# A change to a kernel

A Trainium2 kernel in raw Bass. Each change is traced through the code before it is run; then its result is given, and at the end why.

## The inputs

From the reference program:

~~~python
kernel_name = 'mk_adaln_attn_ffn_d1_seqx_r8_05dfe0'
~~~

The reference program's inputs, by name, type and shape:

~~~text
x: float32 [32, 128, 128]
cond_512: float32 [32, 64]
L0_cond_weight: float32 [128, 128]
L0_cond_bias: float32 [128]
L0_cond_affine_w: float32 [128, 64]
L0_cond_affine_b: float32 [128]
L0_attn_W_in: float32 [128, 128]
L0_attn_b_in: float32 [128]
L0_attn_W_out: float32 [128, 128]
L0_attn_b_out: float32 [128]
L0_attn_decay: float32 []
L0_attn_mix: float32 []
L0_cond2_k_aff_w: float32 [128, 64]
L0_cond2_k_aff_b: float32 [128]
L0_cond2_k_w: float32 [128, 128]
L0_cond2_k_b: float32 [128]
L0_cond2_o_aff_w: float32 [128, 64]
L0_cond2_o_aff_b: float32 [128]
L0_cond2_o_w: float32 [128, 128]
L0_cond2_o_b: float32 [128]
L0_ffn_gate_w: float32 [128, 8]
L0_ffn_w1: float32 [8, 128, 512]
L0_ffn_b1: float32 [8, 512]
L0_ffn_w2: float32 [8, 512, 128]
L0_ffn_b2: float32 [8, 128]
~~~

## The kernel

This version passes the check below. Parts that the changes do not touch are left out, as marked.

~~~python
from contextlib import ExitStack
import concourse.bass as bass
from concourse import mybir
F32 = mybir.dt.float32
U32 = mybir.dt.uint32
ALU = mybir.AluOpType
ACT = mybir.ActivationFunctionType
AX = mybir.AxisListType.X
P = 128
CLAMP = 256.0
EPS = 1e-8
def adaln_attn_ffn(
    nc, x, cond, cw, c_bias, c_affw, c_affb, w_in, b_in, w_out, b_out, decay, mix,
    k_affw, k_affb, k_w, k_b, o_affw, o_affb, o_w, o_b, gate_w, w1, b1, w2, b2, out,
):
    B, L, C = x.shape
    WD = cond.shape[1]
    NE, _, F = w1.shape
    H, D = 16, C // 16
    assert L == P and C == P and D == 8
    G = 4
    GT = G * L
    NG = B // G
    NO = H // 2 + 1
    WRAP = H // 2
    UW = WRAP + H
    NLO = 3
    KQ = 4
    NCH = H // KQ
    FK = F // P
    T = B * L
    CAP = T + P
    NS = (T + NE * (P - 1)) // P
    RW = 2 * C + 2
    CZ, CX, CWT, CID = 0, C, 2 * C, 2 * C + 1
    SKIP = 2 * T
    xg = x.rearrange("(g k) t c -> g t k c", k=G)
    out_rows = out.rearrange("b t c -> (b t) c")
    rows_dram = nc.dram_tensor("expert_rows", (NE * CAP + P, RW), F32, kind="Internal").ap()
    with ExitStack() as ctx:
        def sb(name, shape, dt=F32):
            return ctx.enter_context(nc.sbuf_tensor(name, shape, dt))
        def sem(name):
            return ctx.enter_context(nc.semaphore(name))
        bank = [ctx.enter_context(nc.psum_tensor(f"bank{i}", [P, 512], F32)) for i in range(6)]
        ps_e = ctx.enter_context(nc.psum_tensor("ps_e", [P, H, G, H], F32))
        ps_a, ps_b, ps_av, ps_c, ps_d, ps_l = bank
# ... lines 48 to 51 left out
        lower = sb("lower", [P, P])
        ones = sb("ones", [P, P])
# ... lines 54 to 60 left out
        matsT = sb("matsT", [P, 5, P])
# ... lines 62 to 65 left out
        vec = sb("vec", [P, 8])
        scal = sb("scal", [P, 4])
        decayt = sb("decayt", [P, L])
        mods = sb("mods", [P, 3, 2, B])
        styles, demod = mods[:, :, 0, :], mods[:, :, 1, :]
        mod_a = [sb(f"mod_a{p}", [P, 2, 2, G]) for p in range(2)]
# ... lines 72 to 78 left out
        gatew = sb("gatew", [P, NE])
# ... lines 80 to 83 left out
        x_in = [sb(f"x_in{p}", [P, G, C]) for p in range(2)]
        xT = sb("xT", [P, GT])
        xm = sb("xm", [P, GT])
        yaff = sb("yaff", [P, GT])
        ypad = sb("ypad", [P, G, L + 1])
        ymix = sb("ymix", [P, GT])
        inp = sb("inp", [P, GT])
        hT = sb("hT", [P, GT])
        stT = sb("stT", [P, GT])
        x2T = sb("x2T", [P, GT])
        x2tok = sb("x2tok", [P, B, C])
        x2s = sb("x2s", [P, GT])
        kxT = sb("kxT", [P, GT])
        kext = [sb(f"kext{p}", [P, G, 2 * C]) for p in range(2)]
        qk = sb("qk", [P, NO, G, C])
        U = sb("U", [P, NO, G, UW])
        mx = sb("mx", [P, 3, G * H])
        sc = sb("sc", [P, H, G, H])
        e3 = sb("e3", [P, KQ, G, H])
        esum = sb("esum", [P, G * H])
        rinv = sb("rinv", [P, G * H])
        av = [sb(f"av{c}", [P, KQ, GT]) for c in range(H // KQ)]
        att = sb("att", [P, GT])
        attT = sb("attT", [P, GT])
        zT = sb("zT", [P, GT])
        rows = [sb(f"rows{p}", [P, G, RW]) for p in range(2)]
        lmax = sb("lmax", [P, G])
        ld = sb("ld", [P, G, NE])
        le = sb("le", [P, G, NE])
        lsum = sb("lsum", [P, G])
# ... lines 114 to 116 left out
        onehot = sb("onehot", [P, G + 1, NE])
        rank = sb("rank", [P, G, NE])
        mine = sb("mine", [P, G, NE])
        posf = sb("posf", [P, G])
        pos = [sb(f"pos{p}", [P, G], U32) for p in range(2)]
        base = sb("base", [P, NE])
# ... lines 123 to 158 left out
        s_xT_ps = sem("xT_ps")
        s_xT_sb = sem("xT_sb")
        s_xm_sb = sem("xm_sb")
        s_y_ps = sem("y_ps")
        s_y_aff = sem("y_aff")
        s_y_clip = sem("y_clip")
        s_y_mix = sem("y_mix")
        s_inp_sb = sem("inp_sb")
        s_h_ps = sem("h_ps")
        s_h_sb = sem("h_sb")
        s_st_sb = sem("st_sb")
        s_o_ps = sem("o_ps")
        s_x2_sb = sem("x2_sb")
        s_x2t_ps = sem("x2t_ps")
        s_x2tok_sb = sem("x2tok_sb")
        s_x2s_sb = sem("x2s_sb")
        s_kx_ps = sem("kx_ps")
        s_kxT_sb = sem("kxT_sb")
        s_kt_ps = sem("kt_ps")
        s_kext_sb = sem("kext_sb")
        s_qk_sb = sem("qk_sb")
        s_qkhi_sb = sem("qkhi_sb")
        s_ulo_sb = sem("ulo_sb")
        s_mod_a = sem("mod_a")
        s_mod_c = sem("mod_c")
        s_e3_sb = sem("e3_sb")
        s_av3_sb = sem("av3_sb")
        s_u_sb = sem("u_sb")
        s_u_wrap = sem("u_wrap")
        s_m_part = sem("m_part")
        s_m_sb = sem("m_sb")
        s_sc_sb = sem("sc_sb")
        s_e_sb = sem("e_sb")
        s_esum_sb = sem("esum_sb")
        s_rinv_sb = sem("rinv_sb")
        s_av_sb = sem("av_sb")
        s_av_ps = sem("av_ps")
        s_att_sb = sem("att_sb")
        s_at_ps = sem("at_ps")
        s_attT_sb = sem("attT_sb")
        s_z_ps = sem("z_ps")
        s_zT_sb = sem("zT_sb")
        s_zt_ps = sem("zt_ps")
        s_z_rows = sem("z_rows")
        s_lg_ps = sem("lg_ps")
        s_lmax_sb = sem("lmax_sb")
        s_ld_sb = sem("ld_sb")
        s_le_sb = sem("le_sb")
        s_lsum_sb = sem("lsum_sb")
# ... lines 208 to 210 left out
        s_oh_sb = sem("oh_sb")
        s_rank_ps = sem("rank_ps")
        s_rank_sb = sem("rank_sb")
        s_mine_sb = sem("mine_sb")
        s_posf_sb = sem("posf_sb")
        s_pos_sb = sem("pos_sb")
        s_rows_free = sem("rows_free")
        s_base_sb = sem("base_sb")
# ... lines 219 to 239 left out
        def due(n):
            return not isinstance(n, int) or n > 0
        def tiles(ap):
            return ap.rearrange("p (k t) -> p k t", k=G)
        def per_batch(table):
            return table.unsqueeze(2).to_broadcast([P, G, L])
# ... lines 246 to 251 left out
        def run_steps(eng, step):
            step(0, 0, True, True, False, False)
            step(1, 1, True, True, True, False)
            with eng.Fori(0, (NG - 4) // 2) as i:
                for u in range(2):
                    step(i * 2 + (2 + u), u, True, True, True, True)
            step(NG - 2, 0, True, True, True, True)
            step(NG - 1, 1, False, True, True, True)
            step(NG, 0, False, False, True, True)
            step(NG + 1, 1, False, False, False, True)
# ... lines 262 to 319 left out
        def _(gp):
# ... lines 321 to 340 left out
            def products(dst, o0, o1, kx):
                n = o1 - o0
                q = bass.AP(tensor=kx, offset=0, ap=[[G * 2 * C, P], [0, n], [2 * C, G], [1, C]])
                qo = bass.AP(tensor=kx, offset=o0 * D, ap=[[G * 2 * C, P], [D, n], [2 * C, G], [1, C]])
                return gp.tensor_tensor(dst, q, qo, ALU.mult)
            def modulations(g, u):
                gp.tensor_copy(mod_a[u][:, :, :, :], mods[:, 0:2, :, bass.ds(g * G, G)]).then_inc(s_mod_a, 1)
            modulations(0, 0)
            def step(s, u, do_h, do_a, do_b, do_c, do_d):
                ga, gb, gc, gd = s, s - 1, s - 2, s - 3
                if do_h:
                    modulations(s + 1, 1 - u)
                if do_c:
                    gp.tensor_copy(mod_c[u][:, :, :], mods[:, 2, :, bass.ds(gc * G, G)]).then_inc(s_mod_c, 1)
                if do_d:
                    gp.wait_ge(s_x2_rows, gd + 1)
                    gp.wait_ge(s_z_rows, gd + 1)
                    gp.wait_ge(s_pos_sb, gd + 1)
                    gp.nop(nofuse=True)
                    for k in range(G):
                        gp.indirect_dma_start(rows_dram[:, :], bass.IndirectOffsetOnAxis(ap=pos[1 - u][:, k:k + 1], axis=0),
                                              rows[1 - u][:, k, :], None).then_inc(scat[1 - u], 16)
                if do_a:
                    gp.wait_ge(s_x2_sb, ga + 1)
                    gp.tensor_tensor(tiles(x2s[:, :]), tiles(x2T[:, :]), per_batch(mod_a[u][:, 1, 0, :]), ALU.mult).then_inc(s_x2s_sb, 1)
                if do_b:
                    c = NCH - 1
                    kx = kext[1 - u]
                    gp.wait_ge(s_e3_sb, gb + 1)
                    if due(gb * NCH - 1):
                        gp.wait_ge(s_av_ps, gb * NCH - 1)
                    ec = e3[:, :, :, :].rearrange("p o k h -> p (o k h)").unsqueeze(2).to_broadcast([P, KQ * G * H, D])
                    vo = bass.AP(tensor=kx, offset=c * KQ * D, ap=[[G * 2 * C, P], [D, KQ], [2 * C, G], [1, C]])
                    gp.tensor_tensor(av[c][:, :, :].rearrange("p o (kh d) -> p (o kh) d", d=D), ec, vo, ALU.mult).then_inc(s_av3_sb, 1)
                if do_d:
                    gp.wait_ge(scat[1 - u], (gd + u + 1) * (8 * G))
                    gp.nop(nofuse=True)
                    gp.sem_inc(s_rows_free, 1)
                if do_a:
                    gp.wait_ge(s_kext_sb, ga + 1)
                    if due(ga):
                        gp.wait_ge(s_u_sb, ga)
                    products(qk[:, NLO:NO, :, :], NLO, NO, kext[u]).then_inc(s_qkhi_sb, 1)
            step(0, 0, True, True, False, False, False)
            step(1, 1, True, True, True, False, False)
            step(2, 0, True, True, True, True, False)
            with gp.Fori(0, (NG - 4) // 2) as i:
                step(i * 2 + 3, 1, True, True, True, True, True)
                step(i * 2 + 4, 0, True, True, True, True, True)
            step(NG - 1, 1, False, True, True, True, True)
            step(NG, 0, False, False, True, True, True)
            step(NG + 1, 1, False, False, False, True, True)
            step(NG + 2, 0, False, False, False, False, True)
            def send(i, u, n):
                gp.wait_ge(s_orow_sb, i + 1)
                gp.wait_ge(s_oid_sb, i + 1)
                gp.nop(nofuse=True)
                gp.indirect_dma_start(out_rows, bass.IndirectOffsetOnAxis(ap=oid[u][:, 0:1], axis=0), orow[u], None,
                                      bounds_check=T - 1, oob_is_err=False).then_inc(o_out[u], 16)
            with gp.Fori(0, NS // 3) as i:
                for u in range(3):
# ... lines 402 to 405 left out
        def _(pe):
            mm = nc.tensor.matmul
            def transpose4(dst, src):
                for k in range(G):
                    last = nc.tensor.transpose(dst[:, k * P:(k + 1) * P], src(k), ident[:, :])
                return last
# ... lines 412 to 424 left out
            for j in range(3):
                last = mm(ps_l[:, j * B:(j + 1) * B], sqT[:, j, :], styles2[:, j, :], start=True, stop=True)
            last.then_inc(s_dem_ps, 1)
            pe.wait_ge(s_gate_ld, 16)
            def value_sums(g, c):
                if c == NCH - 1:
                    pe.wait_ge(s_av3_sb, g + 1)
                else:
                    pe.wait_ge(s_av_sb, g * (NCH - 1) + (c + 1))
                if c == 0 and due(g):
                    pe.wait_ge(s_att_sb, g)
                for o in range(KQ):
                    last = mm(ps_av[:, :], ident[:, :], av[c][:, o, :], start=c == 0 and o == 0, stop=c == NCH - 2 and o == KQ - 1)
                last.then_inc(s_av_ps, 1)
            def head_turn(g, u):
                pe.wait_ge(x_ld[u], (g - u) * 8 + 16)
                if due(g):
                    pe.wait_ge(s_kext_sb, g)
                transpose4(ps_a, lambda k: x_in[u][:, k, :]).then_inc(s_xT_ps, 1)
            def head_product(g):
                pe.wait_ge(s_xm_sb, g + 1)
                mm(ps_b[:, :], matsT[:, 0, :], xm[:, :], start=True, stop=True).then_inc(s_y_ps, 1)
            head_turn(0, 0)
            head_product(0)
            def step(s, u, do_h, do_a, do_b, do_c):
                ga, gb, gc = s, s - 1, s - 2
                if do_a:
                    pe.wait_ge(s_inp_sb, ga + 1)
                    mm(ps_a[:, :], matsT[:, 1, :], inp[:, :], start=True, stop=True).then_inc(s_h_ps, 1)
                if do_c:
                    pe.wait_ge(s_att_sb, gc + 1)
                    transpose4(ps_c, lambda k: att[:, k * P:(k + 1) * P]).then_inc(s_at_ps, 1)
                if do_a:
                    pe.wait_ge(s_st_sb, ga + 1)
                    mm(ps_b[:, :], matsT[:, 2, :], stT[:, :], start=True, stop=True).then_inc(s_o_ps, 1)
                if do_c:
                    pe.wait_ge(s_attT_sb, gc + 1)
                    mm(ps_d[:, :], matsT[:, 4, :], attT[:, :], start=True, stop=True).then_inc(s_z_ps, 1)
                if do_a:
                    pe.wait_ge(s_x2_sb, ga + 1)
                    transpose4(ps_a, lambda k: x2T[:, k * P:(k + 1) * P]).then_inc(s_x2t_ps, 1)
                    pe.wait_ge(s_x2s_sb, ga + 1)
                    mm(ps_b[:, :], matsT[:, 3, :], x2s[:, :], start=True, stop=True).then_inc(s_kx_ps, 1)
                if do_c:
                    pe.wait_ge(s_zT_sb, gc + 1)
                    for k in range(G):
                        last = mm(ps_l[:, k * NE:(k + 1) * NE], zT[:, k * P:(k + 1) * P], gatew[:, :], start=True, stop=True)
                    last.then_inc(s_lg_ps, 1)
                    transpose4(ps_c, lambda k: zT[:, k * P:(k + 1) * P]).then_inc(s_zt_ps, 1)
                if do_b:
                    value_sums(gb, 0)
                if do_a:
                    pe.wait_ge(s_kxT_sb, ga + 1)
                    transpose4(ps_a, lambda k: kxT[:, k * P:(k + 1) * P]).then_inc(s_kt_ps, 1)
                if do_c:
                    pe.wait_ge(s_oh_sb, gc + 1)
                    oh = onehot[:, :, :].rearrange("p k e -> p (k e)")
                    mm(ps_l[:, 64:64 + (G + 1) * NE], lower[:, :], oh, start=True, stop=False)
                    for k in range(1, G + 1):
                        last = mm(ps_l[:, 64 + k * NE:64 + (G + 1) * NE], ones[:, :], oh[:, 0:(G + 1 - k) * NE], start=False, stop=k == G)
                    last.then_inc(s_rank_ps, 1)
                if do_h:
                    head_turn(s + 1, 1 - u)
                if do_b:
                    value_sums(gb, 1)
                if do_h:
                    head_product(s + 1)
                if do_b:
                    value_sums(gb, 3)
                    value_sums(gb, 2)
# ... lines 495 to 523 left out
            def down_expert(q, u):
                return table_entry(0, q * 3 + u, mybir.EngineType.PE, NE - 1)
# ... lines 526 to 555 left out
        def _(act):
# ... lines 557 to 577 left out
            def affine4(dst, src, scales, bias):
                for k in range(G):
                    last = a(dst[:, k * P:(k + 1) * P], src[:, k * P:(k + 1) * P], ACT.Identity,
                             scale=scales[:, k:k + 1], bias=bias)
                return last
            act.preload_act_table(ACT.Exp)
            act.wait_ge(s_setup_done, 1)
            def head_copies(g, u):
                act.wait_ge(s_mod_a, g + 1)
                act.wait_ge(s_xT_ps, g + 1)
                affine4(xm, ps_a, mod_a[u][:, 0, 0, :], 0.0).then_inc(s_xm_sb, 1)
                if due(g):
                    act.wait_ge(s_x2_sb, g)
                a(xT[:, :], ps_a[:, :], ACT.Copy).then_inc(s_xT_sb, 1)
            def head_demod(g, u):
                act.wait_ge(s_y_ps, g + 1)
                affine4(yaff, ps_b, mod_a[u][:, 0, 1, :], vec[:, 3:4]).then_inc(s_y_aff, 1)
            head_copies(0, 0)
            head_demod(0, 0)
            def step(s, u, do_h, do_a, do_b, do_c):
                ga, gb, gc = s, s - 1, s - 2
                if do_a:
                    act.wait_ge(s_y_clip, ga + 1)
                    a(tiles(ymix[:, :]), ypad[:, :, 1:L + 1], ACT.Copy, scale=scal[:, 1:2]).then_inc(s_y_mix, 1)
                if do_c:
                    act.wait_ge(s_rows_free, gc + 1)
                    a(rows[u][:, :, CX:CX + C], x2tok[:, bass.ds(gc * G, G), :], ACT.Copy)
                    a(rows[u][:, :, CID:CID + 1], tokid[:, bass.ds(gc * G, G)].unsqueeze(2), ACT.Copy).then_inc(s_x2_rows, 1)
                if do_a:
                    act.wait_ge(s_h_ps, ga + 1)
                    a(hT[:, :], ps_a[:, :], ACT.Relu, bias=vec[:, 4:5]).then_inc(s_h_sb, 1)
                if do_c:
                    act.wait_ge(s_mod_c, gc + 1)
                    act.wait_ge(s_at_ps, gc + 1)
                    affine4(attT, ps_c, mod_c[u][:, 0, :], 0.0).then_inc(s_attT_sb, 1)
                if do_b:
                    act.wait_ge(s_sc_sb, gb + 1)
                    a(ps_e[:, :, :, :], sc[:, :, :, :], ACT.Exp, scale=float(D) ** -0.5).then_inc(s_e_sb, 1)
                    a(e3[:, :, :, :], sc[:, H - KQ:H, :, :], ACT.Exp, scale=float(D) ** -0.5).then_inc(s_e3_sb, 1)
                if do_c:
                    act.wait_ge(s_z_ps, gc + 1)
                    affine4(zT, ps_d, mod_c[u][:, 1, :], vec[:, 7:8]).then_inc(s_zT_sb, 1)
                if do_a:
                    act.wait_ge(s_x2t_ps, ga + 1)
                    a(x2tok[:, bass.ds(ga * G, G), :], tiles(ps_a[:, :]), ACT.Copy).then_inc(s_x2tok_sb, 1)
                    act.wait_ge(s_kx_ps, ga + 1)
                    affine4(kxT, ps_b, mod_a[u][:, 1, 1, :], vec[:, 6:7]).then_inc(s_kxT_sb, 1)
                if do_c:
                    act.wait_ge(s_zt_ps, gc + 1)
                    a(rows[u][:, :, CZ:CZ + C], tiles(ps_c[:, :]), ACT.Copy).then_inc(s_z_rows, 1)
                    act.wait_ge(s_ld_sb, gc + 1)
                    a(le[:, :, :], ld[:, :, :], ACT.Exp).then_inc(s_le_sb, 1)
                if do_a:
                    act.wait_ge(s_kt_ps, ga + 1)
                    for r in range(2):
                        last = a(kext[u][:, :, r * C:(r + 1) * C], tiles(ps_a[:, :]), ACT.Copy)
                    last.then_inc(s_kext_sb, 1)
                if do_h:
                    head_copies(s + 1, 1 - u)
                    head_demod(s + 1, 1 - u)
            run_steps(act, step)
            def z_copy(q, u):
                act.wait_ge(s_zt2_ps, q * 3 + (u + 1))
                a(zt[u][:, :], ps_z, ACT.Copy).then_inc(s_zt2_sb, 1)
            def gelu(q, u):
                act.wait_ge(s_hb_sb, q * 3 + (u + 1))
                a(hg[u], hb[u], ACT.Gelu).then_inc(s_hg_sb, 1)
# ... lines 645 to 674 left out
        def _(dve):
# ... lines 676 to 699 left out
            tt(demod, inv[:, :, :], newt[:, :, :], ALU.mult).then_inc(s_setup_done, 1)
            def shifted(o1):
                return bass.AP(tensor=U, offset=o1 * G * UW + WRAP - o1,
                               ap=[[NO * G * UW, P], [G * UW - 1, H - NO], [UW, G], [1, H]])
            def heads(ap):
                return ap.rearrange("p (k h) -> p k h", k=G)
            def step(s, u, do_h, do_a, do_b, do_c):
                ga, gb, gc = s, s - 1, s - 2
                kx = kext[1 - u]
                if do_b:
                    dve.wait_ge(s_kext_sb, gb + 1)
                    q = bass.AP(tensor=kx, offset=0, ap=[[G * 2 * C, P], [0, NLO], [2 * C, G], [1, C]])
                    qo = bass.AP(tensor=kx, offset=0, ap=[[G * 2 * C, P], [D, NLO], [2 * C, G], [1, C]])
                    tt(qk[:, 0:NLO, :, :], q, qo, ALU.mult).then_inc(s_qk_sb, 1)
                    dve.wait_ge(s_qk_sb, gb + 1)
                    v.reduce_sum(U[:, 0:NLO, :, WRAP:UW], qk[:, 0:NLO, :, :].rearrange("p o k (h d) -> p (o k) h d", d=D), AX).then_inc(s_ulo_sb, 1)
                if do_a:
                    dve.wait_ge(s_y_aff, ga + 1)
                    ts(ypad[:, :, 1:L + 1], tiles(yaff[:, :]), CLAMP, -CLAMP, ALU.min, ALU.max).then_inc(s_y_clip, 1)
                if do_b:
                    dve.wait_ge(s_qkhi_sb, gb + 1)
                    v.reduce_sum(U[:, NLO:NO, :, WRAP:UW], qk[:, NLO:NO, :, :].rearrange("p o k (h d) -> p (o k) h d", d=D), AX).then_inc(s_u_sb, 1)
                if do_a:
                    dve.wait_ge(s_y_mix, ga + 1)
                    v.scalar_tensor_tensor(tiles(inp[:, :]), ypad[:, :, 0:L], scal[:, 2:3], tiles(ymix[:, :]),
                                           ALU.mult, ALU.add).then_inc(s_inp_sb, 1)
                if do_c:
                    dve.wait_ge(s_av_ps, (gc + 1) * NCH)
                    dve.wait_ge(s_rinv_sb, gc + 1)
                    tt(att[:, :].rearrange("p (h d) -> p h d", d=D), ps_av[:, :].rearrange("p (h d) -> p h d", d=D),
                       rinv[:, :].unsqueeze(2).to_broadcast([P, G * H, D]), ALU.mult).then_inc(s_att_sb, 1)
                if do_b:
                    dve.wait_ge(s_u_sb, gb + 1)
                    v.tensor_copy(U[:, 1:WRAP, :, 0:WRAP], U[:, 1:WRAP, :, H:UW]).then_inc(s_u_wrap, 1)
                    v.reduce_max(heads(mx[:, 0, :]), U[:, :, :, WRAP:UW].rearrange("p o k h -> p k h o"), AX)
                    dve.wait_ge(s_u_wrap, gb + 1)
                    v.reduce_max(heads(mx[:, 1, :]), shifted(1).rearrange("p o k h -> p k h o"), AX).then_inc(s_m_part, 1)
                    dve.wait_ge(s_m_part, gb + 1)
                    tt(mx[:, 2, :], mx[:, 0, :], mx[:, 1, :], ALU.max).then_inc(s_m_sb, 1)
                if do_a:
                    dve.wait_ge(s_h_sb, ga + 1)
                    for k in range(G):
                        last = v.tensor_tensor_scan(stT[:, k * L:(k + 1) * L], decayt[:, :], hT[:, k * L:(k + 1) * L], 0.0,
                                                    ALU.mult, ALU.add)
                    last.then_inc(s_st_sb, 1)
                if do_b:
                    dve.wait_ge(s_m_sb, gb + 1)
                    if due(gb):
                        dve.wait_ge(s_e3_sb, gb)
                    m = heads(mx[:, 2, :]).unsqueeze(1)
                    tt(sc[:, 0:NO, :, :], U[:, :, :, WRAP:UW], m.to_broadcast([P, NO, G, H]), ALU.subtract)
                    tt(sc[:, NO:H, :, :][:, ::-1, :, :], shifted(1), m.to_broadcast([P, H - NO, G, H]), ALU.subtract).then_inc(s_sc_sb, 1)
                if do_a:
                    dve.wait_ge(s_o_ps, ga + 1)
                    v.scalar_tensor_tensor(x2T[:, :], ps_b[:, :], vec[:, 5:6], xT[:, :], ALU.add, ALU.add).then_inc(s_x2_sb, 1)
                def value_products(c):
                    back = (3, 2, 0)[c]
                    if due(gb * NCH - back):
                        dve.wait_ge(s_av_ps, gb * NCH - back)
                    ec = ps_e[:, c * KQ:(c + 1) * KQ, :, :].rearrange("p o k h -> p (o k h)").unsqueeze(2).to_broadcast([P, KQ * G * H, D])
                    vo = bass.AP(tensor=kx, offset=c * KQ * D, ap=[[G * 2 * C, P], [D, KQ], [2 * C, G], [1, C]])
                    tt(av[c][:, :, :].rearrange("p o (kh d) -> p (o kh) d", d=D), ec, vo, ALU.mult).then_inc(s_av_sb, 1)
                if do_b:
                    dve.wait_ge(s_e_sb, gb + 1)
                    value_products(0)
                    v.reduce_sum(heads(esum[:, :]), ps_e[:, :, :, :].rearrange("p o k h -> p k h o"), AX).then_inc(s_esum_sb, 1)
                if do_c:
                    dve.wait_ge(s_lg_ps, gc + 1)
                    lg = ps_l[:, 0:G * NE].rearrange("p (k e) -> p k e", k=G)
                    v.reduce_max(lmax[:, :], lg, AX).then_inc(s_lmax_sb, 1)
                    dve.wait_ge(s_lmax_sb, gc + 1)
                    tt(ld[:, :, :], lg, lmax[:, :].unsqueeze(2).to_broadcast([P, G, NE]), ALU.subtract).then_inc(s_ld_sb, 1)
                    dve.wait_ge(s_ld_sb, gc + 1)
                    ts(hit[:, :, :], ld[:, :, :], 0.0, -float(2 * NE), ALU.is_equal, ALU.mult).then_inc(s_hit_sb, 1)
                    dve.wait_ge(s_hit_sb, gc + 1)
                    tt(score[:, :, :], hit[:, :, :], iota_e[:, :, :], ALU.add).then_inc(s_score_sb, 1)
                    dve.wait_ge(s_score_sb, gc + 1)
                    v.tensor_reduce(smin[:, :], score[:, :, :], AX, ALU.min).then_inc(s_smin_sb, 1)
                    dve.wait_ge(s_smin_sb, gc + 1)
                    tt(onehot[:, 0:G, :], score[:, :, :], smin[:, :].unsqueeze(2).to_broadcast([P, G, NE]), ALU.is_equal).then_inc(s_oh_sb, 1)
                if do_b:
                    value_products(1)
                    dve.wait_ge(s_esum_sb, gb + 1)
                    v.reciprocal(rinv[:, :], esum[:, :]).then_inc(s_rinv_sb, 1)
                    value_products(2)
                if do_c:
                    dve.wait_ge(s_le_sb, gc + 1)
                    v.reduce_sum(lsum[:, :], le[:, :, :], AX).then_inc(s_lsum_sb, 1)
                    dve.wait_ge(s_rank_ps, gc + 1)
                    rk = ps_l[:, 64:64 + G * NE].rearrange("p (k e) -> p k e", k=G)
                    dve.wait_ge(s_base_sb, gc + 1)
                    tt(rank[:, :, :], rk, base[:, :].unsqueeze(1).to_broadcast([P, G, NE]), ALU.add).then_inc(s_rank_sb, 1)
                    dve.wait_ge(s_rank_sb, gc + 1)
                    tt(mine[:, :, :], rank[:, :, :], onehot[:, 0:G, :], ALU.mult).then_inc(s_mine_sb, 1)
                    tt(base[:, :], base[:, :], ps_l[:, 64 + G * NE:64 + (G + 1) * NE], ALU.add).then_inc(s_base_sb, 1)
                    dve.wait_ge(s_mine_sb, gc + 1)
                    v.reduce_sum(posf[:, :], mine[:, :, :], AX).then_inc(s_posf_sb, 1)
                    dve.wait_ge(s_lsum_sb, gc + 1)
                    dve.wait_ge(s_rows_free, gc + 1)
                    v.reciprocal(rows[u][:, :, CWT:CWT + 1], lsum[:, :].unsqueeze(2))
                    dve.wait_ge(s_posf_sb, gc + 1)
                    v.tensor_copy(pos[u][:, :], posf[:, :]).then_inc(s_pos_sb, 1)
            run_steps(dve, step)
            dve.wait_ge(s_base_sb, NG + 1)
            v.tensor_copy(tail_row[:, :], base[:, :]).then_inc(s_tail_row, 1)
            then(tt(cnt[:, :], base[:, :], ecap[:, :], ALU.subtract))
            then(tt(more[:, :, :], cnt[:, :].unsqueeze(2).to_broadcast([P, NE, B]), iota_k[:, :, :], ALU.is_gt))
# ... lines 807 to 853 left out
_INS = ['x', 'cond_512', 'L0_cond_weight', 'L0_cond_bias', 'L0_cond_affine_w', 'L0_cond_affine_b', 'L0_attn_W_in',
# ... lines 855 to 857 left out
def kernel(**inputs):
# ... lines 859 to 863 left out
    for name in _INS:
# ... lines 865 to 867 left out
        args.append(nc.dram_tensor(f"in_{name}_dram", a.shape, mybir.dt.from_np(a.dtype), kind="ExternalInput").ap())
    shape = tuple(inputs['x'].shape)
    args.append(nc.dram_tensor("out_0_dram", shape, mybir.dt.float32, kind="ExternalOutput").ap())
# ... lines 871 to 874 left out
~~~

## The check

Each version is built for the chip and then run in the instruction-level simulator with its race detector on. The run must end, and the outputs must be finite and agree with the reference within bounds. A version can fail by a data race, a semaphore race, a deadlock, NaN or inf, wrong values, a read of memory that it has not written, or a refusal by the build. The simulator fills memory that was never written with NaN and refuses most reads of bytes that still belong to an earlier tile.

## Change 1, to the kernel above

~~~diff
--- before.py
+++ after.py
@@ -250,15 +250,16 @@
             return nc.values_load(tail_row[0:1, ex:ex + 1], engines=(engine,), min_val=ex * CAP, max_val=ex * CAP + T,
                                   skip_runtime_bounds_check_because="an expert has no more rows than there are tokens")
         def run_steps(eng, step):
-            step(0, 0, True, True, False, False)
-            step(1, 1, True, True, True, False)
+            step(0, 0, True, True, False, False, False)
+            step(1, 1, True, True, True, False, False)
+            step(2, 0, True, True, True, True, False)
             with eng.Fori(0, (NG - 4) // 2) as i:
-                for u in range(2):
-                    step(i * 2 + (2 + u), u, True, True, True, True)
-            step(NG - 2, 0, True, True, True, True)
-            step(NG - 1, 1, False, True, True, True)
-            step(NG, 0, False, False, True, True)
-            step(NG + 1, 1, False, False, False, True)
+                step(i * 2 + 3, 1, True, True, True, True, True)
+                step(i * 2 + 4, 0, True, True, True, True, True)
+            step(NG - 1, 1, False, True, True, True, True)
+            step(NG, 0, False, False, True, True, True)
+            step(NG + 1, 1, False, False, False, True, True)
+            step(NG + 2, 0, False, False, False, False, True)
         block = ctx.enter_context(nc.Block())
         @block.sync
         def _(sp):
@@ -352,6 +353,9 @@
                     modulations(s + 1, 1 - u)
                 if do_c:
                     gp.tensor_copy(mod_c[u][:, :, :], mods[:, 2, :, bass.ds(gc * G, G)]).then_inc(s_mod_c, 1)
+                if do_a:
+                    gp.wait_ge(s_x2_sb, ga + 1)
+                    gp.tensor_tensor(tiles(x2s[:, :]), tiles(x2T[:, :]), per_batch(mod_a[u][:, 1, 0, :]), ALU.mult).then_inc(s_x2s_sb, 1)
                 if do_d:
                     gp.wait_ge(s_x2_rows, gd + 1)
                     gp.wait_ge(s_z_rows, gd + 1)
@@ -360,9 +364,6 @@
                     for k in range(G):
                         gp.indirect_dma_start(rows_dram[:, :], bass.IndirectOffsetOnAxis(ap=pos[1 - u][:, k:k + 1], axis=0),
                                               rows[1 - u][:, k, :], None).then_inc(scat[1 - u], 16)
-                if do_a:
-                    gp.wait_ge(s_x2_sb, ga + 1)
-                    gp.tensor_tensor(tiles(x2s[:, :]), tiles(x2T[:, :]), per_batch(mod_a[u][:, 1, 0, :]), ALU.mult).then_inc(s_x2s_sb, 1)
                 if do_b:
                     c = NCH - 1
                     kx = kext[1 - u]
@@ -381,16 +382,7 @@
                     if due(ga):
                         gp.wait_ge(s_u_sb, ga)
                     products(qk[:, NLO:NO, :, :], NLO, NO, kext[u]).then_inc(s_qkhi_sb, 1)
-            step(0, 0, True, True, False, False, False)
-            step(1, 1, True, True, True, False, False)
-            step(2, 0, True, True, True, True, False)
-            with gp.Fori(0, (NG - 4) // 2) as i:
-                step(i * 2 + 3, 1, True, True, True, True, True)
-                step(i * 2 + 4, 0, True, True, True, True, True)
-            step(NG - 1, 1, False, True, True, True, True)
-            step(NG, 0, False, False, True, True, True)
-            step(NG + 1, 1, False, False, False, True, True)
-            step(NG + 2, 0, False, False, False, False, True)
+            run_steps(gp, step)
             def send(i, u, n):
                 gp.wait_ge(s_orow_sb, i + 1)
                 gp.wait_ge(s_oid_sb, i + 1)
@@ -426,72 +418,81 @@
                 last = mm(ps_l[:, j * B:(j + 1) * B], sqT[:, j, :], styles2[:, j, :], start=True, stop=True)
             last.then_inc(s_dem_ps, 1)
             pe.wait_ge(s_gate_ld, 16)
-            def value_sums(g, c):
+            def value_sums(g, c, offsets=range(KQ)):
                 if c == NCH - 1:
                     pe.wait_ge(s_av3_sb, g + 1)
                 else:
                     pe.wait_ge(s_av_sb, g * (NCH - 1) + (c + 1))
                 if c == 0 and due(g):
                     pe.wait_ge(s_att_sb, g)
-                for o in range(KQ):
+                for o in offsets:
                     last = mm(ps_av[:, :], ident[:, :], av[c][:, o, :], start=c == 0 and o == 0, stop=c == NCH - 2 and o == KQ - 1)
-                last.then_inc(s_av_ps, 1)
+                if o == KQ - 1:
+                    last.then_inc(s_av_ps, 1)
             def head_turn(g, u):
                 pe.wait_ge(x_ld[u], (g - u) * 8 + 16)
-                if due(g):
-                    pe.wait_ge(s_kext_sb, g)
-                transpose4(ps_a, lambda k: x_in[u][:, k, :]).then_inc(s_xT_ps, 1)
+                transpose4(ps_d, lambda k: x_in[u][:, k, :]).then_inc(s_xT_ps, 1)
             def head_product(g):
                 pe.wait_ge(s_xm_sb, g + 1)
                 mm(ps_b[:, :], matsT[:, 0, :], xm[:, :], start=True, stop=True).then_inc(s_y_ps, 1)
             head_turn(0, 0)
             head_product(0)
-            def step(s, u, do_h, do_a, do_b, do_c):
-                ga, gb, gc = s, s - 1, s - 2
+            def step(s, u, do_h, do_a, do_b, do_c, do_d):
+                ga, gb, gc, gd = s, s - 1, s - 2, s - 3
                 if do_a:
                     pe.wait_ge(s_inp_sb, ga + 1)
+                    if due(ga):
+                        pe.wait_ge(s_kext_sb, ga)
                     mm(ps_a[:, :], matsT[:, 1, :], inp[:, :], start=True, stop=True).then_inc(s_h_ps, 1)
-                if do_c:
-                    pe.wait_ge(s_att_sb, gc + 1)
-                    transpose4(ps_c, lambda k: att[:, k * P:(k + 1) * P]).then_inc(s_at_ps, 1)
-                if do_a:
-                    pe.wait_ge(s_st_sb, ga + 1)
-                    mm(ps_b[:, :], matsT[:, 2, :], stT[:, :], start=True, stop=True).then_inc(s_o_ps, 1)
-                if do_c:
-                    pe.wait_ge(s_attT_sb, gc + 1)
-                    mm(ps_d[:, :], matsT[:, 4, :], attT[:, :], start=True, stop=True).then_inc(s_z_ps, 1)
-                if do_a:
-                    pe.wait_ge(s_x2_sb, ga + 1)
-                    transpose4(ps_a, lambda k: x2T[:, k * P:(k + 1) * P]).then_inc(s_x2t_ps, 1)
-                    pe.wait_ge(s_x2s_sb, ga + 1)
-                    mm(ps_b[:, :], matsT[:, 3, :], x2s[:, :], start=True, stop=True).then_inc(s_kx_ps, 1)
-                if do_c:
-                    pe.wait_ge(s_zT_sb, gc + 1)
-                    for k in range(G):
-                        last = mm(ps_l[:, k * NE:(k + 1) * NE], zT[:, k * P:(k + 1) * P], gatew[:, :], start=True, stop=True)
-                    last.then_inc(s_lg_ps, 1)
-                    transpose4(ps_c, lambda k: zT[:, k * P:(k + 1) * P]).then_inc(s_zt_ps, 1)
-                if do_b:
-                    value_sums(gb, 0)
-                if do_a:
-                    pe.wait_ge(s_kxT_sb, ga + 1)
-                    transpose4(ps_a, lambda k: kxT[:, k * P:(k + 1) * P]).then_inc(s_kt_ps, 1)
-                if do_c:
-                    pe.wait_ge(s_oh_sb, gc + 1)
+                if do_d:
+                    pe.wait_ge(s_oh_sb, gd + 1)
                     oh = onehot[:, :, :].rearrange("p k e -> p (k e)")
                     mm(ps_l[:, 64:64 + (G + 1) * NE], lower[:, :], oh, start=True, stop=False)
                     for k in range(1, G + 1):
                         last = mm(ps_l[:, 64 + k * NE:64 + (G + 1) * NE], ones[:, :], oh[:, 0:(G + 1 - k) * NE], start=False, stop=k == G)
                     last.then_inc(s_rank_ps, 1)
+                if do_c:
+                    value_sums(gc, 2, range(0, KQ // 2))
+                if do_a:
+                    pe.wait_ge(s_st_sb, ga + 1)
+                    mm(ps_b[:, :], matsT[:, 2, :], stT[:, :], start=True, stop=True).then_inc(s_o_ps, 1)
+                if do_c:
+                    value_sums(gc, 2, range(KQ // 2, KQ))
+                if do_a:
+                    pe.wait_ge(s_x2_sb, ga + 1)
+                    transpose4(ps_a, lambda k: x2T[:, k * P:(k + 1) * P]).then_inc(s_x2t_ps, 1)
                 if do_h:
                     head_turn(s + 1, 1 - u)
-                if do_b:
-                    value_sums(gb, 1)
+                if do_a:
+                    pe.wait_ge(s_x2s_sb, ga + 1)
+                    mm(ps_b[:, :], matsT[:, 3, :], x2s[:, :], start=True, stop=True).then_inc(s_kx_ps, 1)
+                if do_c:
+                    pe.wait_ge(s_att_sb, gc + 1)
+                    if due(gc):
+                        pe.wait_ge(s_z_rows, gc)
+                    transpose4(ps_c, lambda k: att[:, k * P:(k + 1) * P]).then_inc(s_at_ps, 1)
+                if do_a:
+                    pe.wait_ge(s_kxT_sb, ga + 1)
+                    transpose4(ps_a, lambda k: kxT[:, k * P:(k + 1) * P]).then_inc(s_kt_ps, 1)
                 if do_h:
                     head_product(s + 1)
                 if do_b:
+                    value_sums(gb, 0)
+                if do_c:
+                    pe.wait_ge(s_attT_sb, gc + 1)
+                    mm(ps_d[:, :], matsT[:, 4, :], attT[:, :], start=True, stop=True).then_inc(s_z_ps, 1)
+                if do_b:
+                    value_sums(gb, 1)
+                if do_c:
+                    pe.wait_ge(s_zT_sb, gc + 1)
+                    if due(gc):
+                        pe.wait_ge(s_base_sb, gc + 1)
+                    for k in range(G):
+                        last = mm(ps_l[:, k * NE:(k + 1) * NE], zT[:, k * P:(k + 1) * P], gatew[:, :], start=True, stop=True)
+                    last.then_inc(s_lg_ps, 1)
+                    transpose4(ps_c, lambda k: zT[:, k * P:(k + 1) * P]).then_inc(s_zt_ps, 1)
+                if do_b:
                     value_sums(gb, 3)
-                    value_sums(gb, 2)
             run_steps(pe, step)
             pe.wait_ge(s_tab_sb, 1)
             pe.wait_ge(s_exp_ld, 64)
@@ -585,56 +586,56 @@
             def head_copies(g, u):
                 act.wait_ge(s_mod_a, g + 1)
                 act.wait_ge(s_xT_ps, g + 1)
-                affine4(xm, ps_a, mod_a[u][:, 0, 0, :], 0.0).then_inc(s_xm_sb, 1)
+                affine4(xm, ps_d, mod_a[u][:, 0, 0, :], 0.0).then_inc(s_xm_sb, 1)
                 if due(g):
                     act.wait_ge(s_x2_sb, g)
-                a(xT[:, :], ps_a[:, :], ACT.Copy).then_inc(s_xT_sb, 1)
+                a(xT[:, :], ps_d[:, :], ACT.Copy).then_inc(s_xT_sb, 1)
             def head_demod(g, u):
                 act.wait_ge(s_y_ps, g + 1)
                 affine4(yaff, ps_b, mod_a[u][:, 0, 1, :], vec[:, 3:4]).then_inc(s_y_aff, 1)
             head_copies(0, 0)
             head_demod(0, 0)
-            def step(s, u, do_h, do_a, do_b, do_c):
+            def step(s, u, do_h, do_a, do_b, do_c, do_d):
                 ga, gb, gc = s, s - 1, s - 2
                 if do_a:
                     act.wait_ge(s_y_clip, ga + 1)
                     a(tiles(ymix[:, :]), ypad[:, :, 1:L + 1], ACT.Copy, scale=scal[:, 1:2]).then_inc(s_y_mix, 1)
+                    act.wait_ge(s_h_ps, ga + 1)
+                    a(hT[:, :], ps_a[:, :], ACT.Relu, bias=vec[:, 4:5]).then_inc(s_h_sb, 1)
                 if do_c:
                     act.wait_ge(s_rows_free, gc + 1)
                     a(rows[u][:, :, CX:CX + C], x2tok[:, bass.ds(gc * G, G), :], ACT.Copy)
                     a(rows[u][:, :, CID:CID + 1], tokid[:, bass.ds(gc * G, G)].unsqueeze(2), ACT.Copy).then_inc(s_x2_rows, 1)
                 if do_a:
-                    act.wait_ge(s_h_ps, ga + 1)
-                    a(hT[:, :], ps_a[:, :], ACT.Relu, bias=vec[:, 4:5]).then_inc(s_h_sb, 1)
+                    act.wait_ge(s_x2t_ps, ga + 1)
+                    a(x2tok[:, bass.ds(ga * G, G), :], tiles(ps_a[:, :]), ACT.Copy).then_inc(s_x2tok_sb, 1)
+                if do_b:
+                    act.wait_ge(s_sc_sb, gb + 1)
+                    a(ps_e[:, :, :, :], sc[:, :, :, :], ACT.Exp, scale=float(D) ** -0.5).then_inc(s_e_sb, 1)
+                    a(e3[:, :, :, :], sc[:, H - KQ:H, :, :], ACT.Exp, scale=float(D) ** -0.5).then_inc(s_e3_sb, 1)
+                if do_a:
+                    act.wait_ge(s_kx_ps, ga + 1)
+                    affine4(kxT, ps_b, mod_a[u][:, 1, 1, :], vec[:, 6:7]).then_inc(s_kxT_sb, 1)
+                if do_h:
+                    head_copies(s + 1, 1 - u)
+                if do_a:
+                    act.wait_ge(s_kt_ps, ga + 1)
+                    for r in range(2):
+                        last = a(kext[u][:, :, r * C:(r + 1) * C], tiles(ps_a[:, :]), ACT.Copy)
+                    last.then_inc(s_kext_sb, 1)
                 if do_c:
                     act.wait_ge(s_mod_c, gc + 1)
                     act.wait_ge(s_at_ps, gc + 1)
                     affine4(attT, ps_c, mod_c[u][:, 0, :], 0.0).then_inc(s_attT_sb, 1)
-                if do_b:
-                    act.wait_ge(s_sc_sb, gb + 1)
-                    a(ps_e[:, :, :, :], sc[:, :, :, :], ACT.Exp, scale=float(D) ** -0.5).then_inc(s_e_sb, 1)
-                    a(e3[:, :, :, :], sc[:, H - KQ:H, :, :], ACT.Exp, scale=float(D) ** -0.5).then_inc(s_e3_sb, 1)
+                if do_h:
+                    head_demod(s + 1, 1 - u)
                 if do_c:
                     act.wait_ge(s_z_ps, gc + 1)
                     affine4(zT, ps_d, mod_c[u][:, 1, :], vec[:, 7:8]).then_inc(s_zT_sb, 1)
-                if do_a:
-                    act.wait_ge(s_x2t_ps, ga + 1)
-                    a(x2tok[:, bass.ds(ga * G, G), :], tiles(ps_a[:, :]), ACT.Copy).then_inc(s_x2tok_sb, 1)
-                    act.wait_ge(s_kx_ps, ga + 1)
-                    affine4(kxT, ps_b, mod_a[u][:, 1, 1, :], vec[:, 6:7]).then_inc(s_kxT_sb, 1)
-                if do_c:
                     act.wait_ge(s_zt_ps, gc + 1)
                     a(rows[u][:, :, CZ:CZ + C], tiles(ps_c[:, :]), ACT.Copy).then_inc(s_z_rows, 1)
                     act.wait_ge(s_ld_sb, gc + 1)
                     a(le[:, :, :], ld[:, :, :], ACT.Exp).then_inc(s_le_sb, 1)
-                if do_a:
-                    act.wait_ge(s_kt_ps, ga + 1)
-                    for r in range(2):
-                        last = a(kext[u][:, :, r * C:(r + 1) * C], tiles(ps_a[:, :]), ACT.Copy)
-                    last.then_inc(s_kext_sb, 1)
-                if do_h:
-                    head_copies(s + 1, 1 - u)
-                    head_demod(s + 1, 1 - u)
             run_steps(act, step)
             def z_copy(q, u):
                 act.wait_ge(s_zt2_ps, q * 3 + (u + 1))
@@ -703,55 +704,9 @@
                                ap=[[NO * G * UW, P], [G * UW - 1, H - NO], [UW, G], [1, H]])
             def heads(ap):
                 return ap.rearrange("p (k h) -> p k h", k=G)
-            def step(s, u, do_h, do_a, do_b, do_c):
-                ga, gb, gc = s, s - 1, s - 2
+            def step(s, u, do_h, do_a, do_b, do_c, do_d):
+                ga, gb, gc, gd = s, s - 1, s - 2, s - 3
                 kx = kext[1 - u]
-                if do_b:
-                    dve.wait_ge(s_kext_sb, gb + 1)
-                    q = bass.AP(tensor=kx, offset=0, ap=[[G * 2 * C, P], [0, NLO], [2 * C, G], [1, C]])
-                    qo = bass.AP(tensor=kx, offset=0, ap=[[G * 2 * C, P], [D, NLO], [2 * C, G], [1, C]])
-                    tt(qk[:, 0:NLO, :, :], q, qo, ALU.mult).then_inc(s_qk_sb, 1)
-                    dve.wait_ge(s_qk_sb, gb + 1)
-                    v.reduce_sum(U[:, 0:NLO, :, WRAP:UW], qk[:, 0:NLO, :, :].rearrange("p o k (h d) -> p (o k) h d", d=D), AX).then_inc(s_ulo_sb, 1)
-                if do_a:
-                    dve.wait_ge(s_y_aff, ga + 1)
-                    ts(ypad[:, :, 1:L + 1], tiles(yaff[:, :]), CLAMP, -CLAMP, ALU.min, ALU.max).then_inc(s_y_clip, 1)
-                if do_b:
-                    dve.wait_ge(s_qkhi_sb, gb + 1)
-                    v.reduce_sum(U[:, NLO:NO, :, WRAP:UW], qk[:, NLO:NO, :, :].rearrange("p o k (h d) -> p (o k) h d", d=D), AX).then_inc(s_u_sb, 1)
-                if do_a:
-                    dve.wait_ge(s_y_mix, ga + 1)
-                    v.scalar_tensor_tensor(tiles(inp[:, :]), ypad[:, :, 0:L], scal[:, 2:3], tiles(ymix[:, :]),
-                                           ALU.mult, ALU.add).then_inc(s_inp_sb, 1)
-                if do_c:
-                    dve.wait_ge(s_av_ps, (gc + 1) * NCH)
-                    dve.wait_ge(s_rinv_sb, gc + 1)
-                    tt(att[:, :].rearrange("p (h d) -> p h d", d=D), ps_av[:, :].rearrange("p (h d) -> p h d", d=D),
-                       rinv[:, :].unsqueeze(2).to_broadcast([P, G * H, D]), ALU.mult).then_inc(s_att_sb, 1)
-                if do_b:
-                    dve.wait_ge(s_u_sb, gb + 1)
-                    v.tensor_copy(U[:, 1:WRAP, :, 0:WRAP], U[:, 1:WRAP, :, H:UW]).then_inc(s_u_wrap, 1)
-                    v.reduce_max(heads(mx[:, 0, :]), U[:, :, :, WRAP:UW].rearrange("p o k h -> p k h o"), AX)
-                    dve.wait_ge(s_u_wrap, gb + 1)
-                    v.reduce_max(heads(mx[:, 1, :]), shifted(1).rearrange("p o k h -> p k h o"), AX).then_inc(s_m_part, 1)
-                    dve.wait_ge(s_m_part, gb + 1)
-                    tt(mx[:, 2, :], mx[:, 0, :], mx[:, 1, :], ALU.max).then_inc(s_m_sb, 1)
-                if do_a:
-                    dve.wait_ge(s_h_sb, ga + 1)
-                    for k in range(G):
-                        last = v.tensor_tensor_scan(stT[:, k * L:(k + 1) * L], decayt[:, :], hT[:, k * L:(k + 1) * L], 0.0,
-                                                    ALU.mult, ALU.add)
-                    last.then_inc(s_st_sb, 1)
-                if do_b:
-                    dve.wait_ge(s_m_sb, gb + 1)
-                    if due(gb):
-                        dve.wait_ge(s_e3_sb, gb)
-                    m = heads(mx[:, 2, :]).unsqueeze(1)
-                    tt(sc[:, 0:NO, :, :], U[:, :, :, WRAP:UW], m.to_broadcast([P, NO, G, H]), ALU.subtract)
-                    tt(sc[:, NO:H, :, :][:, ::-1, :, :], shifted(1), m.to_broadcast([P, H - NO, G, H]), ALU.subtract).then_inc(s_sc_sb, 1)
-                if do_a:
-                    dve.wait_ge(s_o_ps, ga + 1)
-                    v.scalar_tensor_tensor(x2T[:, :], ps_b[:, :], vec[:, 5:6], xT[:, :], ALU.add, ALU.add).then_inc(s_x2_sb, 1)
                 def value_products(c):
                     back = (3, 2, 0)[c]
                     if due(gb * NCH - back):
@@ -760,9 +715,77 @@
                     vo = bass.AP(tensor=kx, offset=c * KQ * D, ap=[[G * 2 * C, P], [D, KQ], [2 * C, G], [1, C]])
                     tt(av[c][:, :, :].rearrange("p o (kh d) -> p (o kh) d", d=D), ec, vo, ALU.mult).then_inc(s_av_sb, 1)
                 if do_b:
+                    dve.wait_ge(s_kext_sb, gb + 1)
+                    q = bass.AP(tensor=kx, offset=0, ap=[[G * 2 * C, P], [0, NLO], [2 * C, G], [1, C]])
+                    qo = bass.AP(tensor=kx, offset=0, ap=[[G * 2 * C, P], [D, NLO], [2 * C, G], [1, C]])
+                    tt(qk[:, 0:NLO, :, :], q, qo, ALU.mult).then_inc(s_qk_sb, 1)
+                if do_a:
+                    dve.wait_ge(s_y_aff, ga + 1)
+                    ts(ypad[:, :, 1:L + 1], tiles(yaff[:, :]), CLAMP, -CLAMP, ALU.min, ALU.max).then_inc(s_y_clip, 1)
+                if do_b:
+                    dve.wait_ge(s_qk_sb, gb + 1)
+                    v.reduce_sum(U[:, 0:NLO, :, WRAP:UW], qk[:, 0:NLO, :, :].rearrange("p o k (h d) -> p (o k) h d", d=D), AX).then_inc(s_ulo_sb, 1)
+                if do_a:
+                    dve.wait_ge(s_y_mix, ga + 1)
+                    v.scalar_tensor_tensor(tiles(inp[:, :]), ypad[:, :, 0:L], scal[:, 2:3], tiles(ymix[:, :]),
+                                           ALU.mult, ALU.add).then_inc(s_inp_sb, 1)
+                if do_b:
+                    dve.wait_ge(s_qkhi_sb, gb + 1)
+                    v.reduce_sum(U[:, NLO:NO, :, WRAP:UW], qk[:, NLO:NO, :, :].rearrange("p o k (h d) -> p (o k) h d", d=D), AX).then_inc(s_u_sb, 1)
+                if do_a:
+                    dve.wait_ge(s_h_sb, ga + 1)
+                    for k in range(G):
+                        last = v.tensor_tensor_scan(stT[:, k * L:(k + 1) * L], decayt[:, :], hT[:, k * L:(k + 1) * L], 0.0,
+                                                    ALU.mult, ALU.add)
+                    last.then_inc(s_st_sb, 1)
+                if do_b:
+                    dve.wait_ge(s_u_sb, gb + 1)
+                    v.tensor_copy(U[:, 1:WRAP, :, 0:WRAP], U[:, 1:WRAP, :, H:UW]).then_inc(s_u_wrap, 1)
+                    v.reduce_max(heads(mx[:, 0, :]), U[:, :, :, WRAP:UW].rearrange("p o k h -> p k h o"), AX)
+                    dve.wait_ge(s_u_wrap, gb + 1)
+                    v.reduce_max(heads(mx[:, 1, :]), shifted(1).rearrange("p o k h -> p k h o"), AX).then_inc(s_m_part, 1)
+                if do_a:
+                    dve.wait_ge(s_o_ps, ga + 1)
+                    v.scalar_tensor_tensor(x2T[:, :], ps_b[:, :], vec[:, 5:6], xT[:, :], ALU.add, ALU.add).then_inc(s_x2_sb, 1)
+                if do_b:
+                    dve.wait_ge(s_m_part, gb + 1)
+                    tt(mx[:, 2, :], mx[:, 0, :], mx[:, 1, :], ALU.max).then_inc(s_m_sb, 1)
+                    dve.wait_ge(s_m_sb, gb + 1)
+                    if due(gb):
+                        dve.wait_ge(s_e3_sb, gb)
+                    m = heads(mx[:, 2, :]).unsqueeze(1)
+                    tt(sc[:, 0:NO, :, :], U[:, :, :, WRAP:UW], m.to_broadcast([P, NO, G, H]), ALU.subtract)
+                    tt(sc[:, NO:H, :, :][:, ::-1, :, :], shifted(1), m.to_broadcast([P, H - NO, G, H]), ALU.subtract).then_inc(s_sc_sb, 1)
+                if do_c:
+                    dve.wait_ge(s_av_ps, (gc + 1) * NCH)
+                    dve.wait_ge(s_rinv_sb, gc + 1)
+                    tt(att[:, :].rearrange("p (h d) -> p h d", d=D), ps_av[:, :].rearrange("p (h d) -> p h d", d=D),
+                       rinv[:, :].unsqueeze(2).to_broadcast([P, G * H, D]), ALU.mult).then_inc(s_att_sb, 1)
+                if do_d:
+                    dve.wait_ge(s_le_sb, gd + 1)
+                    v.reduce_sum(lsum[:, :], le[:, :, :], AX).then_inc(s_lsum_sb, 1)
+                    dve.wait_ge(s_rank_ps, gd + 1)
+                    rk = ps_l[:, 64:64 + G * NE].rearrange("p (k e) -> p k e", k=G)
+                    dve.wait_ge(s_base_sb, gd + 1)
+                    tt(rank[:, :, :], rk, base[:, :].unsqueeze(1).to_broadcast([P, G, NE]), ALU.add).then_inc(s_rank_sb, 1)
+                    dve.wait_ge(s_rank_sb, gd + 1)
+                    tt(mine[:, :, :], rank[:, :, :], onehot[:, 0:G, :], ALU.mult).then_inc(s_mine_sb, 1)
+                    tt(base[:, :], base[:, :], ps_l[:, 64 + G * NE:64 + (G + 1) * NE], ALU.add).then_inc(s_base_sb, 1)
+                    dve.wait_ge(s_mine_sb, gd + 1)
+                    v.reduce_sum(posf[:, :], mine[:, :, :], AX).then_inc(s_posf_sb, 1)
+                    dve.wait_ge(s_lsum_sb, gd + 1)
+                    dve.wait_ge(s_rows_free, gd + 1)
+                    v.reciprocal(rows[1 - u][:, :, CWT:CWT + 1], lsum[:, :].unsqueeze(2))
+                    dve.wait_ge(s_posf_sb, gd + 1)
+                    v.tensor_copy(pos[1 - u][:, :], posf[:, :]).then_inc(s_pos_sb, 1)
+                if do_b:
                     dve.wait_ge(s_e_sb, gb + 1)
                     value_products(0)
                     v.reduce_sum(heads(esum[:, :]), ps_e[:, :, :, :].rearrange("p o k h -> p k h o"), AX).then_inc(s_esum_sb, 1)
+                    value_products(1)
+                    dve.wait_ge(s_esum_sb, gb + 1)
+                    v.reciprocal(rinv[:, :], esum[:, :]).then_inc(s_rinv_sb, 1)
+                    value_products(2)
                 if do_c:
                     dve.wait_ge(s_lg_ps, gc + 1)
                     lg = ps_l[:, 0:G * NE].rearrange("p (k e) -> p k e", k=G)
@@ -777,28 +800,6 @@
                     v.tensor_reduce(smin[:, :], score[:, :, :], AX, ALU.min).then_inc(s_smin_sb, 1)
                     dve.wait_ge(s_smin_sb, gc + 1)
                     tt(onehot[:, 0:G, :], score[:, :, :], smin[:, :].unsqueeze(2).to_broadcast([P, G, NE]), ALU.is_equal).then_inc(s_oh_sb, 1)
-                if do_b:
-                    value_products(1)
-                    dve.wait_ge(s_esum_sb, gb + 1)
-                    v.reciprocal(rinv[:, :], esum[:, :]).then_inc(s_rinv_sb, 1)
-                    value_products(2)
-                if do_c:
-                    dve.wait_ge(s_le_sb, gc + 1)
-                    v.reduce_sum(lsum[:, :], le[:, :, :], AX).then_inc(s_lsum_sb, 1)
-                    dve.wait_ge(s_rank_ps, gc + 1)
-                    rk = ps_l[:, 64:64 + G * NE].rearrange("p (k e) -> p k e", k=G)
-                    dve.wait_ge(s_base_sb, gc + 1)
-                    tt(rank[:, :, :], rk, base[:, :].unsqueeze(1).to_broadcast([P, G, NE]), ALU.add).then_inc(s_rank_sb, 1)
-                    dve.wait_ge(s_rank_sb, gc + 1)
-                    tt(mine[:, :, :], rank[:, :, :], onehot[:, 0:G, :], ALU.mult).then_inc(s_mine_sb, 1)
-                    tt(base[:, :], base[:, :], ps_l[:, 64 + G * NE:64 + (G + 1) * NE], ALU.add).then_inc(s_base_sb, 1)
-                    dve.wait_ge(s_mine_sb, gc + 1)
-                    v.reduce_sum(posf[:, :], mine[:, :, :], AX).then_inc(s_posf_sb, 1)
-                    dve.wait_ge(s_lsum_sb, gc + 1)
-                    dve.wait_ge(s_rows_free, gc + 1)
-                    v.reciprocal(rows[u][:, :, CWT:CWT + 1], lsum[:, :].unsqueeze(2))
-                    dve.wait_ge(s_posf_sb, gc + 1)
-                    v.tensor_copy(pos[u][:, :], posf[:, :]).then_inc(s_pos_sb, 1)
             run_steps(dve, step)
             dve.wait_ge(s_base_sb, NG + 1)
             v.tensor_copy(tail_row[:, :], base[:, :]).then_inc(s_tail_row, 1)
~~~

### Trace

1. Hunks in order.
- `run_steps` gains `do_d` and step `NG + 2`; the loop starts at step 3.
- GpSimd: the `x2s` product moves ahead of the scatter block; uses `run_steps`.
- PE: `value_sums` takes `offsets`; `head_turn` writes `ps_d`, dropping the `s_kext_sb` wait, which moves to the h matmul on `ps_a`; the rank matmul (`ps_l`) moves to `do_d`; chunk 2 of `ps_av` moves to `do_c`, in two halves; new waits `s_z_rows`, `s_base_sb`.
- ACT: `head_copies` reads `ps_d`; blocks reordered.
- DVE: blocks reordered; the rank/`pos` block moves to `do_d` with `rows[1 - u]`, `pos[1 - u]`.
The setup lines and the tail (initial `s_rows_free`, `s_base_sb`, the `x_in` loads, `finish`, `tile_step`) are left out.

2. Steps and counts. `run_steps` equals GpSimd's old list: a covers groups 0..NG-1 at s = 0..NG-1, b at 1..NG, c at 2..NG+1, d at 3..NG+2. Group gd = s-3 has parity 1-u, matching `rows[1 - u]` that ACT filled as `rows[u]` a step earlier. `s_av_ps` still rises in chunk order 0, 1, 3, 2; only the second half (o = 3) increments. So `(gc + 1) * NCH` and `back = (3, 2, 0)` keep their meaning.

3. Is there a cycle in middle step s? GpSimd's `x2s` needs `s_x2_sb` s+1: DVE's y chain needs `s_y_aff` s+1 (ACT, step s-1), then h matmul, relu, scan, o matmul. Between h and o, PE waits `s_oh_sb` s-2 and `s_av_sb` 3(s-2)+3, both from DVE step s-1. ACT's `s_rows_free` s-1 comes after relu; the passing GpSimd block waits `s_x2_rows` of the same group before incrementing, and group 0 waits for 1, so the start value exceeds the scatters counted; with a start of 2, s-1 is met by the scatter of group s-4 in step s-1. With a start of 1 the passing code would still run, ACT waiting on GpSimd's step s scatter of group s-3; here that scatter needs `s_pos_sb` s-2 from DVE step s, after `x2T` and `att`, which need only relu from ACT. No cycle either way.

4. Rest of step s. DVE `att` needs `s_av_ps` 4(s-1): PE's second half, before the x2 transpose. DVE d block needs `s_rank_ps` (early PE), `s_le_sb` s-2 (ACT end of s-1). `s_e_sb` s comes from ACT after the x2tok copy, which needs only `s_x2_sb`. PE `value_sums(gb, 0)` needs DVE's product 0; `value_products(1)` waits for 4gb-2, and `(2)` for 4gb, both earlier. DVE's c block waits `s_lg_ps`: PE needs attT (ACT, after kext), zT, and `s_base_sb` gc+1, raised by DVE's d block of gd = gc-1 (it waits gd+1 and makes gd+2). `value_sums(gb, 3)` needs GpSimd's av3, after the scatter issue needing `s_z_rows` s-2 (step s-1). Everything resolves.

5. `ps_d`, writer `head_turn(s+1)` against ACT's zT read in step s-1 (group s-3). PE waited `s_zT_sb` gc+1 in step s-1 before the logits, so that read is complete. For s = 1 no z exists yet, and the earlier readers are `head_copies(1)`: xm, covered by `s_xm_sb` in `head_product(1)`, and the xT copy. PE step 1 waits `s_x2_sb` 2; does DVE's `x2T` follow the xT copy? `s_xT_sb` is not waited on in the printed lines, but `s_y_aff` 2 is raised by ACT after the copy in queue order, and the PSUM page calls ScalarE's queue strict FIFO. PE also waits `s_inp_sb`, behind `s_y_aff`.

6. `ps_d`, z matmul in step s against `head_copies(s+1)`. PE waits `s_attT_sb` gc+1; ACT issues attT after both `ps_d` reads and the kext copies. This is a read-then-write order through a later ACT instruction's completion, the kind the passing code uses for `ps_a`; more directly, the FIFO queue places the xT copy three instruction groups before attT. Ordered.

7. `ps_a`. h write: `s_kext_sb` ga covers the previous kext read. x2 transpose: follows the relu via `s_st_sb`. kt transpose: `s_kxT_sb`, raised by ACT after the x2tok copy. `ps_b`: o matmul follows `head_demod` via `s_inp_sb`; kx matmul follows `x2T` via `s_x2s_sb`; `head_product(s+1)` follows the kxT read via `s_kxT_sb`. `ps_c`: att transpose waits `s_z_rows` gc; zt transpose follows attT via `s_attT_sb`.

8. `ps_l`, one bank, two regions. Rank matmul for gd waits `s_oh_sb` gd+1, which follows DVE's `lg` reads. Logits for gc wait `s_base_sb` gc+1, the `base` update being DVE's last rank-region read of gd. For gc = 0 there is no rank yet. `start=True` of logits cannot cut the rank group, issued contiguously. `onehot` for gc is rewritten after DVE waited `s_rank_ps` and `s_mine_sb`.

9. `ps_av` and `att`. Chunk 0 of gb waits `s_att_sb` gb, the read of group gb-1 = gc. The group stays open across steps while other matmuls use other banks. DVE overwrites `att` in step s; PE's transpose of step s-1 preceded `s_lg_ps`, waited by DVE in s-1. `rinv`: read for gc, then rewritten for gb later in the same DVE step. `value_products(2)` waits 4gb, the second half of gc.

10. `ps_e`, `e3`, `sc`, `le`, `ld`. ACT's exp for gb waits `s_sc_sb`, after DVE's step s-1 products. `e3` for gb against GpSimd's av3 of gb-1 (step s-1): `s_sc_sb` follows `s_qkhi_sb` gb+1, which GpSimd raises in step s-1 after av3. `le` for gc against `lsum` of gd: `s_ld_sb` gc+1 follows the d block, which waited `s_lsum_sb`. `ld` rewrite follows `s_le_sb` gd+1.

11. `kext[u]` written by ACT in step s (group s); the last readers of group s-2 on each engine ran in step s-1: DVE products and av3, both before `s_sc_sb` s, waited by ACT earlier in step s. At s = NG-1 likewise.

12. `mod_a`, `mod_c`, `xm`, `xT`. `modulations(s+1, 1-u)` overwrites the buffer of group s-1; its last ACT read is kxT in step s-1, before `s_kext_sb` s, waited at the end of GpSimd step s-1; `head_demod(s-1)` ran in step s-2. `mod_c[u]` for gc: the readers of group gc-2 ended ACT step s-2, before kext of s-1. For s = NG+1, no `s_kext_sb` wait in step NG; group NG-3's zT read is covered by `s_z_rows` gd+1 = NG-2 in step NG. `xT` waits `s_x2_sb`. `yaff` follows the clip via `s_y_clip`.

13. `x2s`, `pos`. `x2s` rewrite in step s follows kx of s-1 via `s_kext_sb`. `pos[1-u]` waits `s_rows_free` gd+1 as before. `s_ulo_sb` is never waited on, but the `s_u_sb` wait covers the later reduce.

14. Weighing. No cycle and no unordered pair appears. The riskiest new access is the z matmul on `ps_d` over the xT copy, closed by `pe.wait_ge(s_attT_sb, gc + 1)`. The reload of `x_in` rests on left-out lines. A pass is forecast.

Verdict before the run: it passes the check (chance of passing: 77 in 100).

### Result

The version passed the check.

## Why change 1 passed

A near version failed with a data race:

~~~text
PsumBankConflict: PSUM bank conflict (core 0): PE WRITE(bank5) and the earlier DVE READ(bank5) both use PSUM bank 5, partitions 0-31, and nothing orders them: the earlier instruction is DVE instruction #276 and engine PE is only synchronized with DVE instructions through #272.
Prior Instruction I-2577 : DVE TensorTensor out=[dt.float32@base_set:[[8, 128], [1, 8]]] in=[dt.float32@base_set:[[8, 128], [1, 8]], dt.float32@bank5_set+96:[[512, 128], [1, 8]]] op=AluOpType.add  update:S[base_sb]++1
[cut]
~~~

From that version to this one:

~~~diff
--- before.py
+++ after.py
@@ -486,4 +486,6 @@
                 if do_c:
                     pe.wait_ge(s_zT_sb, gc + 1)
+                    if due(gc):
+                        pe.wait_ge(s_base_sb, gc + 1)
                     for k in range(G):
                         last = mm(ps_l[:, k * NE:(k + 1) * NE], zT[:, k * P:(k + 1) * P], gatew[:, :], start=True, stop=True)
~~~

The tightest place is `ps_l` (bank5). PE writes the logits at columns `0:G * NE`. DVE's `base` update reads `ps_l[:, 64 + G * NE:...]`, which is the `bank5_set+96` of I-2577. The Trainium skill, PSUM page, states the rule: two engines in one bank and quadrant collide even on disjoint columns.

In the original kernel the update for group gc-1 ran in DVE's previous step, ahead of the `att` product that PE awaits through `s_att_sb`. The change moves it to `do_d`, after `att` in the same step.

Where `do_b` holds, `value_sums(gb, 0)` still orders the pair, because DVE raises `s_av_sb` after the `do_d` block. In `step(NG + 1, ...)` `do_b` is false, so PE's last DVE wait is `s_att_sb`. The message fits: DVE issues `att`, `lsum`, `rank`, `mine`, `base`, matching #272 to #276. The PE instruction is not shown. It is likely the logits matmul of group NG-1.

`pe.wait_ge(s_base_sb, gc + 1)` closes the gap. The waits `gd + 1` and `NG + 1` imply a start value of 1, so the update for gd = gc-1 brings the semaphore to gc+1. On a chip: not run.

The trace in hindsight. Step 8 decided it: logits wait on `s_base_sb` gc+1. It missed that the wait is needed only in step NG+1; step 14 ranked `ps_d` riskiest instead.

Step 3 is false. "With a start of 1 the passing code would still run": GpSimd's `s_rows_free` increment follows its `s_x2_sb` wait, which needs the relu that ACT issued after its own `s_rows_free` wait. "No cycle either way": the increment follows the `s_e3_sb` wait, raised by ACT after its `s_rows_free` wait. The start is at least 2. Step 4 is false in saying that the x2tok copy "needs only `s_x2_sb`": where `do_c` holds, ACT issues it after its `s_rows_free` wait.

Step 6 is false: "three instruction groups before attT"; one group, the two `kext` copies, lies between.

Steps 3, 4 and 14 rested on left-out lines. The pass settles those for the simulator only.

To carry over. When a pipeline stage that reads a PSUM bank moves to a later step, find the wait that orders it against the next PE write to any columns of that bank. Do this separately for each epilogue step, where a disabled stage removes the waits that order the pair in the steady state.
